# A change to a kernel

A Trainium2 kernel in raw Bass. Each change is traced through the code before it is run; then its result is given, and at the end why.

## The inputs

From the reference program:

~~~python
kernel_name = 'mk_xattn_ffn_d2_seqx_r8_28faa9'
~~~

The reference program's inputs, by name, type and shape:

~~~text
x: float32 [4, 512, 128]
ctx_1024: float32 [4, 77, 128]
mask_BxSxS2_ik0: int32 [4, 512, 77]
L0_xattn_fm_w: float32 [8, 8]
L0_xattn_fm_b: float32 [8]
L0_xattn_fc_w: float32 [128, 256]
L0_xattn_fc_b: float32 [128]
L0_ffn_gate_W: float32 [128, 8]
L0_ffn_W1: float32 [8, 128, 64]
L0_ffn_b1: float32 [8, 64]
L0_ffn_W2: float32 [8, 64, 128]
L0_ffn_b2: float32 [8, 128]
L0_ffn_Ws1: float32 [128, 64]
L0_ffn_bs1: float32 [64]
L0_ffn_Ws2: float32 [64, 128]
L0_ffn_bs2: float32 [128]
L0_ffn_route_scale: float32 []
L1_xattn_Wq: float32 [128, 128]
L1_xattn_bq: float32 [128]
L1_xattn_Wk: float32 [128, 128]
L1_xattn_bk: float32 [128]
L1_xattn_Wv: float32 [128, 128]
L1_xattn_bv: float32 [128]
L1_xattn_Wo: float32 [128, 128]
L1_xattn_bo: float32 [128]
L1_ffn_gate_w: float32 [8, 128]
L1_ffn_gate_up_w: float32 [8, 1024, 128]
L1_ffn_down_w: float32 [8, 128, 512]
~~~

## The kernel

This version passes the check below. Parts that the changes do not touch are left out, as marked.

~~~python
from contextlib import ExitStack
import concourse.bass as bass
from concourse import mybir
F32 = mybir.dt.float32
F32R = mybir.dt.float32r
BF16 = mybir.dt.bfloat16
I32 = mybir.dt.int32
ALU = mybir.AluOpType
ACT = mybir.ActivationFunctionType
AX = mybir.AxisListType
P = 128
NB, SEQ, D = 4, 512, 128
# ... lines 13 to 20 left out
E1, F1 = 8, 512
NT = NB * NI
CH = 2
ROWS = NT * P
NBLK = CH * NT + E1 - 1
EPS = 1e-5
BIG = 3.0e38
SCALE = float(D) ** -0.5
# ... lines 29 to 31 left out
def maxima(G, part):
# ... lines 33 to 36 left out
    elif G < 3 * NG - 1:
        b, n = NB - 1, NI * (G % NG + 1) + 2 * part
    else:
        return []
    return [(b, n), (b, n + 1)]
TURN_MAX = {NG - 1: 1, 2 * NG - 1: 2, 3 * NG - 2: 3}
TURN_KEYS = {2: 1, NG: 2, 2 * NG + 1: 3}
TURN_XN = {1: 2, NG + 1: 3}
EARLY = 2
# ... lines 46 to 53 stand in the diff
LOOP0 = 4
LOOP1 = LOOP0 + (NBLK - 1 - LOOP0) // UNROLL * UNROLL
def two_layer_kernel(nc, A, out):
    with ExitStack() as ctx:
        def sem(name):
            return ctx.enter_context(nc.semaphore(name))
        def sb(name, shape, dt=F32, at=ctx):
            return at.enter_context(nc.sbuf_tensor(name, shape, dt))
        ps = ctx.enter_context(nc.psum_tensor("ps", [P, 8, 512], F32))
        bank = [ps[:, i, :] for i in range(8)]
# ... lines 64 to 93 left out
        mask_i = sb("mask_i", [P, NB, NI * KEYS], I32)
# ... lines 95 to 98 left out
        iota8 = sb("iota8", [P, NT, E0])
        selG = sb("selG", [BR, 4, P], BF16)
        r_s = sb("r_s", [P, NT, E0])
        r_a = sb("r_a", [P, NT, E0])
        r_b = sb("r_b", [P, NT, E0])
        r_o1 = sb("r_o1", [P, NT, E0])
        r_o2 = sb("r_o2", [P, NT, E0])
        r_m = sb("r_m", [P, 6, NT])
# ... lines 107 to 110 left out
        l0 = ExitStack()
        qs = sb("qs", [P, NB, NG, SEQ], at=l0)
        qh = sb("qh", [P, 2, NG, SEQ], F32R, at=l0)
        kst = sb("kst", [P, NG, NB * KEYS + P - KEYS], at=l0)
        kb = sb("kb", [P, NB, NG, GK], F32R, at=l0)
        Vx = sb("Vx", [P, NB, NG * P], at=l0)
        ex = sb("ex", [P, RING, 2, SEQ], at=l0)
        oT = sb("oT", [P, 2, SEQ], at=l0)
        ctxT = sb("ctxT", [P, NB * KEYS], at=l0)
        pack0 = sb("pack0", [P, P + 2 + GH], at=l0)
# ... lines 121 to 124 left out
        bz = sb("bz", [P, 1], at=l0)
        warm = sb("warm", [P, 1], at=l0)
        KT = sb("KT", [P, NB * KEYS], at=l0)
        VT = sb("VT", [P, NB * KEYS], at=l0)
        mx = sb("mx", [P, 2, NI, HEADS], at=l0)
        mT = sb("mT", [HEADS, 2, SEQ], at=l0)
        rec = sb("rec", [P, 2, NI, GH], at=l0)
        on = sb("on", [P, 2, NI, HEADS * FD], at=l0)
        onT = sb("onT", [P, NI, 2, P], at=l0)
        l0.close()
        mlp = ExitStack()
        hraw = sb("hraw", [P, 2, SEQ], at=mlp)
        hg = sb("hg", [P, 2, 4, SEQ], at=mlp)
        hs = sb("hs", [P, 2, SEQ // 2], at=mlp)
# ... lines 139 to 148 stand in the diff
        xg = sb("xg", [P, XR, D])
        xghi = sb("xghi", [P, 2, P], F32R)
        xglo = sb("xglo", [P, 2, P], F32R)
        yb = sb("yb", [P, 2, D])
        sc = sb("sc", [P, 2, NI, KEYS])
        scm = sb("scm", [P, 2, NI])
        pr = sb("pr", [P, NB, NI, KEYS])
        prT = sb("prT", [KEYS, 2, SEQ])
        srec = sb("srec", [P, 2, NI])
        uphi = sb("uphi", [P, E1 * 2 * F1], F32R)
        dnT = sb("dnT", [P, E1 * F1])
        onehot = sb("onehot", [P, CH, NT, E1])
        wgt = sb("wgt", [P, CH, NT])
        cnt = sb("cnt", [P, NT + 1, E1], BF16)
        lower = sb("lower", [P, P], BF16)
        onesb = sb("onesb", [P, P], BF16)
# ... lines 165 to 173 stand in the diff
        m_nb = sb("m_nb", [P, E1])
        m_bb = sb("m_bb", [P, E1])
        m_ce = sb("m_ce", [P, E1])
        m_lt = sb("m_lt", [P, E1, E1])
# ... lines 178 to 192 stand in the diff
        xn_dram = nc.dram_tensor("xn_dram", (ROWS, D), F32, kind="Internal").ap()
        y_dram = nc.dram_tensor("y_dram", (CH * ROWS + NBLK * P, D), F32, kind="Internal").ap()
        XT3 = (5, 0, 5, 0)
        def load_sem(name):
            return sem("ld_" + name)
        ld_x = [load_sem(f"x{b}") for b in range(NB)]
        ld_l0, ld_ctx, ld_w, ld_small, ld_mask = (load_sem(n) for n in ("l0", "ctx", "w", "small", "mask"))
        ld_up = [load_sem(f"up{e}") for e in range(E1)]
        ld_dn = [load_sem(f"dn{e}") for e in range(E1)]
        stored = sem("stored")
        pool_ident, pool_const, pool_moe, pool_mask, pool_pad, pool_kb = (
            sem("pool_" + n) for n in ("ident", "const", "moe", "mask", "pad", "kb"))
        pool_rstd, pool_bias = sem("pool_rstd"), sem("pool_bias")
        dve_zero, pool_zero, pool_qh = sem("dve_zero"), sem("pool_zero"), sem("pool_qh")
        dve_link = sem("dve_link")
        dve_bz, pe_kz, act_kst, pe_vt, act_vx = (sem(n) for n in ("dve_bz", "pe_kz", "act_kst", "pe_vt", "act_vx"))
        pe_fold, dve_fold = sem("pe_fold"), sem("dve_fold")
        dve_mv, dve_xn, pe_xT, xT_ready = sem("dve_mv"), sem("dve_xn"), sem("pe_xT"), sem("act_xT")
        pe_z, act_qs = sem("pe_z"), sem("act_qs")
        pe_max, dve_max, pe_nmT, act_mT = (sem(n) for n in ("pe_max", "dve_max", "pe_nmT", "act_mT"))
        shifted = [[sem(f"shifted{h}{g}") for g in range(NG)] for h in range(2)]
        pe_sc, act_ex, pe_av, act_oT, pe_T, dve_on, pe_onT, act_onT, pe_fc = (
            sem(n) for n in ("pe_sc", "act_ex", "pe_av", "act_oT", "pe_T", "dve_on", "pe_onT", "act_onT", "pe_fc"))
        dve_x = sem("dve_x")
        pe_lg, act_lg, dve_g, pe_gT, dve_gT, pe_G, pe_h, act_h, dve_hg, pe_y = (
            sem(n) for n in ("pe_lg", "act_lg", "dve_g", "pe_gT", "dve_gT", "pe_G", "pe_h", "act_h", "dve_hg", "pe_y"))
        pe_s1, dve_s1, act_s1, pe_pT, act_pT, pe_o1 = (sem(n) for n in ("pe_s1", "dve_s1", "act_s1", "pe_pT", "act_pT", "pe_o1"))
        act_hi, dve_lo = sem("act_hi"), sem("dve_lo")
# ... lines 221 to 228 stand in the diff
        y_loaded = [sem(f"y_loaded{b}") for b in range(NB)]
        act_y, dve_y, dve_out = sem("act_y"), sem("dve_y"), sem("dve_out")
        x_dram = A["x"].rearrange("b (p i) d -> b p i d", p=P)
        out_dram = out.rearrange("b (p i) d -> b p i d", p=P)
        mask_dram = A["mask_BxSxS2_ik0"].rearrange("b (p i) k -> b p i k", p=P)
        xn_rows = xn_dram.rearrange("(p n) d -> p n d", p=P)
        y_rows = y_dram[0:CH * ROWS, :].rearrange("(p c n) d -> p c n d", p=P, c=CH)
        def row(name):
# ... lines 237 to 244 left out
        def _(sp):
# ... lines 246 to 280 left out
            for s in range(2):
                sp.wait_ge(scattered[s], 16 * ((NBLK - s + 1) // 2))
# ... lines 283 to 288 left out
        def wide(ap, *shape):
            return ap.to_broadcast(list(shape))
        @block.gpsimd
        def _(g):
            link = [0]
            def ordered(ins):
                link[0] += 1
                ins.then_inc(pool_const, 1)
                g.wait_ge(pool_const, link[0])
            def band(t, pattern, mult, width, base=0):
                ordered(g.affine_select(out=t, in_=t, compare_op=ALU.is_ge, fill=0.0, base=base,
                                        pattern=pattern, channel_multiplier=mult))
                ordered(g.affine_select(out=t, in_=t, compare_op=ALU.is_ge, fill=0.0, base=width - 1 - base,
                                        pattern=[[-s, n] for s, n in pattern], channel_multiplier=-mult))
            def layernorm_rstd(k, b):
                g.wait_ge(dve_mv, k * NB + b + 1)
                ordered(g.tensor_scalar(rstd[:, b, :], mv[:, b, :, 1], EPS, None, ALU.add))
                g.tensor_tensor(rstd[:, b, :], rstd[:, b, :], neghalf[:, :], ALU.pow).then_inc(pool_rstd, 1)
            ordered(g.memset(ident[:, :], 1.0))
            band(ident[:, :], [[-1, P]], 1, 1)
            g.tensor_copy(identb[:, :], ident[:, :]).then_inc(pool_ident, 1)
            ordered(g.memset(neghalf[:, :], -0.5))
            g.memset(Vx[:, :, :], 0.0)
            g.memset(kst[:, :, NB * KEYS:], 0.0).then_inc(pool_zero, 1)
            def spread_keys(b, g0, g1):
                n = g1 - g0
                g.tensor_tensor(kb[:, b, g0:g1, :].bitcast(F32R).rearrange("p g (j k) -> p g j k", j=GH),
                                wide(kst[:, g0:g1, b * KEYS:(b + 1) * KEYS].unsqueeze(2), P, n, GH, KEYS),
                                wide(maskJ[:, :].unsqueeze(1).unsqueeze(3), P, n, GH, KEYS), ALU.mult).then_inc(pool_kb, 1)
# ... lines 318 to 338 left out
            ordered(g.iota(iota8[:, :, :], pattern=[[0, NT], [-1, E0]], base=E0, channel_multiplier=0,
                           allow_small_or_imprecise_dtypes=True))
            for part in range(3):
                ordered(g.memset(selGt[:, part, :], 1.0))
                band(selGt[:, part, :], [[1, 4 * P]], -H0, H0, base=H0 * E0 * part)
            ordered(g.tensor_tensor(selGt[:, 0, :], selGt[:, 0, :], selGt[:, 1, :], ALU.add))
            ordered(g.tensor_tensor(selGt[:, 0, :], selGt[:, 0, :], selGt[:, 2, :], ALU.add))
            ordered(g.memset(selG[:, :, :], 0.0))
            ordered(g.tensor_copy(selG[0:3 * E0, :, :].rearrange("q c r -> q (c r)"), selGt[:, 0, :]))
            ordered(g.memset(g3[:, :, :, :], 0.0))
            ordered(g.memset(g3[:, :, :, 3 * E0:3 * E0 + 1], 1.0))
            g.wait_ge(ld_small, 16 * N_SMALL)
            ordered(g.tensor_copy(b2p[:, 0, :], b2[:, :]))
            ordered(g.tensor_tensor(b2r[:, :], b2[:, :], b2p[:, 0, :], ALU.subtract))
            ordered(g.tensor_copy(b2p[:, 1, :], b2r[:, :]))
            ordered(g.tensor_tensor(b2r[:, :], b2r[:, :], b2p[:, 1, :], ALU.subtract))
            ordered(g.tensor_copy(b2p[:, 2, :], b2r[:, :]))
            for t in range(3):
                ordered(g.tensor_copy(b2s[GR * t:GR * t + GR, :], b2p[GR * t:GR * t + GR, t, :]))
            ordered(g.tensor_tensor(onecol[:, :], identb[0:BR, FC_ROW:FC_ROW + 1],
                                    identb[0:BR, GR + FC_ROW:GR + FC_ROW + 1], ALU.add))
            g.tensor_tensor(onecol[:, :], onecol[:, :], identb[0:BR, 2 * GR + FC_ROW:2 * GR + FC_ROW + 1], ALU.add)\
# ... lines 361 to 364 left out
            ordered(g.tensor_scalar(maskb[:, :, :], mask_i[:, :, :], 0.0, -BIG, ALU.is_equal, ALU.mult))
# ... lines 366 to 369 left out
            g.tensor_tensor(maskb[:, :, :].rearrange("p b (i k) -> p b i k", i=NI),
                            maskb[:, :, :].rearrange("p b (i k) -> p b i k", i=NI),
                            wide(keyc[:, :].rearrange("p (b i k) -> p b i k", b=NB, i=1), P, NB, NI, KEYS), ALU.add)\
# ... lines 373 to 379 left out
            def const(t, value=None, **iota):
                if value is not None:
                    ordered(g.memset(t, value))
                else:
                    ordered(g.iota(t, allow_small_or_imprecise_dtypes=True, **iota))
            const(lower[:, :], 1.0)
            ordered(g.affine_select(out=lower[:, :], in_=lower[:, :], compare_op=ALU.is_gt, fill=0.0, base=0,
                                    pattern=[[1, P]], channel_multiplier=-1))
            const(onesb[:, :], 1.0)
            const(cnt[:, NT, :], 0.0)
            const(before[:, :, :], 1.0)
            ordered(g.affine_select(out=before[:, :, :], in_=before[:, :, :], compare_op=ALU.is_gt, fill=0.0, base=0,
                                    pattern=[[1, E1], [-1, E1]], channel_multiplier=0))
# ... lines 393 to 401 stand in the diff
                    g.wait_ge(pe_xg, k - XR + 1)
                g.indirect_dma_start(xg[:, k % XR, :], None, xn_dram,
                                     bass.IndirectOffsetOnAxis(ap=src_row[:, k:k + 1], axis=0)).then_inc(gathered[k % XR], 16)
            def scatter(k):
                g.wait_ge(dve_y1, k + 1)
# ... lines 407 to 422 stand in the diff
                scatter(k)
        @block.vector
        def _(v):
            link = [0]
            def step(ins):
                link[0] += 1
                ins.then_inc(dve_link, 1)
            def settle():
                v.wait_ge(dve_link, link[0])
# ... lines 432 to 441 left out
            def layernorm_apply(k, b):
                v.wait_ge(pool_rstd, k * NB + b + 1)
                for i in range(NI):
                    v.tensor_scalar(xn[:, b, i, :], x[:, b, i, :], mv[:, b, i, 0:1], rstd[:, b, i:i + 1],
                                    ALU.subtract, ALU.mult).then_inc(dve_xn, 1)
            def first_best(t0, t1, src, best, onehot_):
                t, n = slice(t0, t1), t1 - t0
                def w(i):
                    return wide(r_m[:, i, t].unsqueeze(2), P, n, E0)
                step(v.tensor_reduce(r_m[:, best, t], src[:, t, :], AX.X, ALU.max))
                settle()
                step(v.tensor_tensor(r_b[:, t, :], src[:, t, :], w(best), ALU.is_equal))
                settle()
                step(v.tensor_tensor(r_b[:, t, :], r_b[:, t, :], iota8[:, t, :], ALU.mult))
                settle()
                step(v.tensor_reduce(r_m[:, best + 1, t], r_b[:, t, :], AX.X, ALU.max))
                settle()
                step(v.tensor_tensor(onehot_[:, t, :], r_b[:, t, :], w(best + 1), ALU.is_equal))
                settle()
            def second_best(t0, t1):
                t = slice(t0, t1)
                step(v.scalar_tensor_tensor(out=r_a[:, t, :], in0=r_o1[:, t, :], scalar=-BIG, in1=r_s[:, t, :],
                                            op0=ALU.mult, op1=ALU.add))
                settle()
                first_best(t0, t1, r_a, 2, r_o2)
            def best_weights(t0, t1):
                m, t = r_m, slice(t0, t1)
                step(v.tensor_tensor(m[:, 4, t], m[:, 0, t], m[:, 2, t], ALU.add))
                settle()
                step(v.reciprocal(m[:, 5, t], m[:, 4, t]))
                settle()
                step(v.tensor_tensor(m[:, 0, t], m[:, 0, t], m[:, 5, t], ALU.mult))
                step(v.tensor_tensor(m[:, 2, t], m[:, 2, t], m[:, 5, t], ALU.mult))
                settle()
            def max_of(b, n):
# ... lines 477 to 480 left out
                v.tensor_reduce(mx[:, b % 2, i, GH * g:GH * g + GH],
                                bank[4 + n % 2][:, 0:GK].rearrange("p (j k) -> p j k", j=GH), AX.X, ALU.max).then_inc(dve_max, 1)
            def normalise(G):
# ... lines 484 to 488 left out
                step(v.reciprocal(rec[:, G % 2, :, :], o[:, :, :, FD]))
                settle()
                v.tensor_tensor(on[:, b % 2, :, GH * FD * g:GH * FD * (g + 1)].rearrange("p i (j f) -> p i j f", j=GH),
                                o[:, :, :, 0:FD], wide(rec[:, G % 2, :, :].unsqueeze(3), P, NI, GH, FD),
                                ALU.mult).then_inc(dve_on, 1)
            def fold(n):
                v.wait_ge(pe_fold, n + 1)
                if n < 2:
                    v.tensor_scalar((KT, VT)[n][:, :], bank[4][:, 0:NB * KEYS], bqkv[:, 1 + n:2 + n], None, ALU.add).then_inc(dve_fold, 1)
                elif n < 4:
                    v.tensor_copy((keyA, keyc)[n - 2][:, :], bank[4][:, 0:NB * KEYS]).then_inc(dve_fold, 1)
                else:
                    v.wait_ge(ld_small, 16 * N_SMALL)
                    v.tensor_tensor(Vo[:, :, 0:D], bank[4][0:KEYS, :].rearrange("k (b d) -> k b d", b=NB),
                                    wide(bo[0:KEYS, :].unsqueeze(1), KEYS, NB, D), ALU.add).then_inc(dve_fold, 1)
            def gate_scores(part, t0, t1):
                t = slice(t0, t1)
                v.wait_ge(act_lg, part + 1)
                step(v.tensor_scalar(r_s[:, t, :], r_s[:, t, :], 1.0, None, ALU.add))
                settle()
                step(v.reciprocal(r_s[:, t, :], r_s[:, t, :]))
                settle()
                step(v.tensor_scalar(r_s[:, t, :], r_s[:, t, :], route_scale[:, 0:1], None, ALU.mult))
                settle()
            def gate_parts(t0, t1):
                t, n = slice(t0, t1), t1 - t0
                step(v.tensor_tensor(r_o1[:, t, :], r_o1[:, t, :], wide(r_m[:, 0, t].unsqueeze(2), P, n, E0), ALU.mult))
                step(v.tensor_tensor(r_o2[:, t, :], r_o2[:, t, :], wide(r_m[:, 2, t].unsqueeze(2), P, n, E0), ALU.mult))
                settle()
                step(v.tensor_tensor(g3r[:, t, :], r_o1[:, t, :], r_o2[:, t, :], ALU.add))
# ... lines 519 to 528 left out
                v.tensor_copy(g3[:, t, 1:3, 0:3 * E0], wide(g3[:, t, 0:1, 0:3 * E0], P, n, 2, 3 * E0)).then_inc(dve_g, 1)
            def attention_out(b):
                v.wait_ge(pe_fc, b + 1)
                v.tensor_tensor(x[:, b, :, :].rearrange("p i d -> p (i d)"), bank[0 if b == NB - 2 else 7],
                                x[:, b, :, :].rearrange("p i d -> p (i d)"), ALU.add).then_inc(dve_x, 1)
# ... lines 534 to 537 left out
            v.tensor_tensor(bz[:, :], fmb, sgn, ALU.mult).then_inc(dve_bz, 1)
# ... lines 539 to 580 left out
            def gated(b, c):
# ... lines 582 to 586 left out
                v.tensor_tensor(hg[:, b % 2, c, :], hraw[:, n % 2, :], bank[3 + n % 2], ALU.mult).then_inc(dve_hg, 1)
            def moe_out(b):
                v.wait_ge(pe_y, b + 1)
                xs = x[:, b, :, :].rearrange("p (a i) d -> p a (i d)", a=2)
                v.tensor_tensor(xs, ps[:, 5:7, 0:2 * D], xs, ALU.add).then_inc(dve_x, 1)
                v.wait_ge(dve_x, NB + b + 1)
                layernorm_stats(b)
            def low_weights(e):
                cols = slice(2 * F1 * e, 2 * F1 * (e + 1))
                v.wait_ge(act_hi, e + 1)
                v.tensor_tensor(uplo[:, cols], uplo[:, cols].bitcast(F32), uphi[:, cols].bitcast(F32), ALU.subtract)\
# ... lines 598 to 604 left out
            first_best(NI, 2 * NI, r_s, 0, r_o1)
            gated(0, 1)
            attention_out(2)
            second_best(NI, 2 * NI)
            gated(0, 2)
            best_weights(NI, 2 * NI)
# ... lines 611 to 618 left out
            late = (EARLY * NI, NT)
            gate_scores(EARLY, *late)
            first_best(*late, r_s, 0, r_o1)
            second_best(*late)
            best_weights(*late)
# ... lines 624 to 639 left out
            def softmax_shift(b):
# ... lines 641 to 645 left out
                step(v.tensor_tensor(s, bank[1 + b % 2][:, 0:NI * KEYS].rearrange("p (i k) -> p i k", i=NI),
                                     maskb[:, b, :].rearrange("p (i k) -> p i k", i=NI), ALU.add))
                settle()
                step(v.tensor_reduce(scm[:, b % 2, :], s, AX.X, ALU.max))
                settle()
                v.scalar_tensor_tensor(out=s, in0=wide(scm[:, b % 2, :].unsqueeze(2), P, NI, KEYS), scalar=-BIG / 2,
                                       in1=s, op0=ALU.max, op1=ALU.subtract).then_inc(dve_s1, 1)
            def attention1_out(b):
                v.wait_ge(pe_o1, b + 1)
                o = ps[:, 6:8, 0:2 * (D + 1)].rearrange("p a (i d) -> p a i d", i=2)
                step(v.reciprocal(srec[:, b % 2, :].rearrange("p (a i) -> p a i", a=2), o[:, :, :, D]))
                settle()
                for t in range(NI):
                    ins = v.scalar_tensor_tensor(out=x[:, b, t, :], in0=o[:, t // 2, t % 2, 0:D], scalar=srec[:, b % 2, t:t + 1],
                                                 in1=x[:, b, t, :], op0=ALU.mult, op1=ALU.add)
# ... lines 661 to 679 left out
            attention1_out(2)
            layernorm_apply(3, 2)
            attention1_out(3)
            layernorm_apply(3, 3)
            low_weights(6)
            low_weights(7)
            v.wait_ge(pe_lg, EARLY + 2)
# ... lines 687 to 702 stand in the diff
            step(v.tensor_copy(m_n[:, :], rank[:, NT, :]))
            settle()
            step(v.tensor_tensor(m_cmp[:, :, :], wide(m_n[:, :].unsqueeze(2), P, E1, NT), iota_n[:, :, :], ALU.is_gt))
            settle()
            step(v.tensor_reduce(m_nb[:, :], m_cmp[:, :, :], AX.X, ALU.add))
            settle()
            step(v.tensor_tensor(m_lt[:, :, :], wide(m_nb[:, :].unsqueeze(1), P, E1, E1), before[:, :, :], ALU.mult))
            settle()
            step(v.tensor_reduce(m_bb[:, :], m_lt[:, :, :], AX.X, ALU.add))
            settle()
            step(v.tensor_tensor(m_ce[:, :], m_bb[:, :], m_nb[:, :], ALU.add))
            step(v.scalar_tensor_tensor(out=m_at[:, :, :], in0=wide(m_bb[:, :].unsqueeze(1), P, NT, E1), scalar=float(P),
                                        in1=rank[:, 0:NT, :], op0=ALU.mult, op1=ALU.add))
            settle()
            step(v.tensor_tensor(m_pe[:, :, :, :], onehot[:, :, :, :], wide(m_at[:, :, :].unsqueeze(1), P, CH, NT, E1), ALU.mult))
            settle()
            step(v.tensor_reduce(m_pos[:, :].rearrange("p (c t) -> p c t", c=CH), m_pe[:, :, :, :], AX.X, ALU.add))
            settle()
            step(v.tensor_copy(m_posi[:, 0, :], m_pos[:, :]))
            settle()
# ... lines 723 to 753 stand in the diff
            step(v.tensor_reduce(m_kf[:, :], m_k[:, :, :], AX.X, ALU.add))
            settle()
            step(v.tensor_scalar(m_kf[:, :], m_kf[:, :], float(E1 - 1), None, ALU.min))
            settle()
            step(v.tensor_copy(blk_e[:, :], m_kf[:, :]))
            end = NBLK - PACK + 3
            body = slice(LOOP0, end)
            step(v.tensor_copy(m_pack[:, body], m_kf[:, LOOP0 - 2:end - 2]))
            for j in range(1, PACK):
                settle()
                step(v.scalar_tensor_tensor(out=m_pack[:, body], in0=m_kf[:, LOOP0 - 2 + j:end - 2 + j],
                                            scalar=float(E1 ** j), in1=m_pack[:, body], op0=ALU.mult, op1=ALU.add))
            settle()
            v.tensor_copy(blk_es[:, body], m_pack[:, body]).then_inc(dve_hot, 1)
            def split_xg(k, s):
# ... lines 769 to 771 left out
                v.tensor_tensor(xglo[:, s, :], bank[7][:, 0:P], xghi[:, s, :].bitcast(F32), ALU.subtract).then_inc(dve_xg, 1)
            def gate_up(k, s, first=False):
# ... lines 774 to 776 left out
                v.tensor_tensor(hh[:, s, :], gl[:, s, :], bank[2 + s], ALU.mult).then_inc(dve_h, 1)
# ... lines 778 to 795 left out
            for k in range(LOOP1, NBLK - 1):
                block_step(k, k % 2)
            gate_up(NBLK - 1, (NBLK - 1) % 2)
            for k in range(NBLK - 3, NBLK):
                copy_y(k, k % 2)
            for b in range(NB):
                v.wait_ge(y_loaded[b], 16)
                for i in range(NI):
                    v.scalar_tensor_tensor(out=x[:, b, i, :], in0=yc[:, b, 0, i, :], scalar=wgt[:, 0, b * NI + i:b * NI + i + 1],
                                           in1=x[:, b, i, :], op0=ALU.mult, op1=ALU.add).then_inc(dve_y, 1)
                v.wait_ge(dve_y, (b + 1) * NI)
                v.wait_ge(act_y, (b + 1) * NI)
                v.tensor_tensor(x[:, b, :, :], x[:, b, :, :], yc[:, b, 1, :, :], ALU.add).then_inc(dve_out, 1)
        @block.scalar
        def _(s):
            def copy_xT(k, b, src):
                s.wait_ge(pe_xT, k * NB + b + 1)
                s.activation(xnT[:, b, :], src, ACT.Copy).then_inc(xT_ready, 1)
            s.wait_ge(ld_l0, 16)
            s.activation(warm[:, 0:1], fmb, ACT.Exp)
            s.wait_ge(dve_bz, 1)
            s.wait_ge(pe_kz, 1)
            def keys(g):
                s.activation(kst[:, g, 0:NB * KEYS], bank[3 + g][:, 0:NB * KEYS], ACT.Exp, bias=bz[:, 0:1], scale=sgn)\
                    .then_inc(act_kst, 1)
            def copy_vx(b):
                s.wait_ge(pe_vt, b + 1)
                s.activation(Vx[0:KEYS, b, :], bank[6 if b == 0 else 7][0:KEYS, :], ACT.Copy).then_inc(act_vx, 1)
            def queries(b, g0, n):
                s.wait_ge(pe_z, b + 1)
                s.activation(qs[:, b, g0:g0 + n, :], ps[:, g0:g0 + n, :], ACT.Exp, bias=bz[:, 0:1], scale=sgn).then_inc(act_qs, n)
            def copy_mT0(g):
# ... lines 828 to 830 left out
                s.activation(mT[0:GH, g % 2, :], bank[7][0:GH, :], ACT.Copy, scale=-1.0).then_inc(act_mT, 1)
            def copy_mT(b):
# ... lines 833 to 835 left out
                s.activation(mT[:, b % 2, :], bank[4][0:HEADS, :], ACT.Copy, scale=-1.0).then_inc(act_mT, 1)
            def copy_oT(G):
# ... lines 838 to 840 left out
                s.activation(oT[:, G % 2, :], bank[6], ACT.Copy).then_inc(act_oT, 1)
            def copy_onT(b, pair):
                s.wait_ge(pe_onT, b * NI + 2 * pair + 2)
                s.activation(onT[:, 2 * pair:2 * pair + 2, :, :].rearrange("p i a t -> p (i a t)"),
                             bank[7], ACT.Copy).then_inc(act_onT, 2)
# ... lines 846 to 859 left out
            def gate_exp(part, t0, t1):
                s.wait_ge(pe_lg, part + 1)
                s.activation(r_s[:, t0:t1, :],
                             bank[5 if part < EARLY else 0][:, t0 * E0:t1 * E0].rearrange("p (i e) -> p i e", i=t1 - t0),
                             ACT.Exp, scale=-1.0).then_inc(act_lg, 1)
            for G in range(STEPS):
# ... lines 866 to 872 left out
                if G < STEPS:
                    for h in range(2):
# ... lines 875 to 880 left out
                        s.activation(ex[0:KEYS, p % RING, :, :], ps[0:KEYS, 2 * h:2 * h + 2, :], ACT.Exp, scale=SCALE).then_inc(act_ex, 1)
# ... lines 882 to 902 left out
            def high_weights(e):
                cols = slice(2 * F1 * e, 2 * F1 * (e + 1))
                s.wait_ge(ld_up[e], 16)
                s.activation(uphi[:, cols], uplo[:, cols].bitcast(F32), ACT.Copy).then_inc(act_hi, 1)
            def gelu0(b, c):
                n = 5 * b + c
                s.wait_ge(pe_h, n + 1)
                if c < 4:
# ... lines 911 to 913 left out
                    s.activation(hraw[:, m % 2, :], bank[1 + n % 2], ACT.Gelu, bias=b1[:, c:c + 1]).then_inc(act_h, 1)
                else:
                    if b >= 2:
                        s.wait_ge(pe_y, b - 1)
                    s.activation(hs[:, b % 2, :], bank[1 + n % 2][:, 0:SEQ // 2], ACT.Gelu, bias=bs1[:, 0:1]).then_inc(act_h, 1)
            for b in range(NB):
                for c in range(5):
# ... lines 921 to 925 left out
                    if b == 1 and c in (0, 1):
                        copy_xT(1, EARLY + c, bank[0])
                    if b == 1 and c == 4:
                        gate_exp(EARLY, EARLY * NI, NT)
# ... lines 930 to 932 left out
            def softmax_exp(b):
                s.wait_ge(dve_s1, b + 1)
                s.activation(pr[:, b], sc[:, b % 2], ACT.Exp, scale=-SCALE).then_inc(act_s1, 1)
            def copy_probs(b):
# ... lines 937 to 939 left out
                s.activation(prT[:, b % 2, :], bank[3][0:KEYS, :], ACT.Copy).then_inc(act_pT, 1)
# ... lines 941 to 949 left out
            copy_xT(2, 3, bank[0])
            softmax_exp(2)
            copy_xT(3, 0, bank[XT3[0]])
            copy_probs(2)
            softmax_exp(3)
            copy_xT(3, 1, bank[XT3[1]])
            copy_probs(3)
# ... lines 957 to 965 stand in the diff
                    s.wait_ge(dve_h, k - 1)
                s.activation(gl[:, s_, :], bank[s_], ACT.Gelu).then_inc(act_gl, 1)
            def copy_hT(k, s_, first=False):
                s.wait_ge(pe_hT, k + 1)
                if not first:
                    s.wait_ge(pe_y1, k - 1)
                s.activation(hhT[:, s_, :, :].rearrange("p c t -> p (c t)"), bank[4], ACT.Copy).then_inc(act_hT, 1)
# ... lines 973 to 980 left out
            for k in range(LOOP1, NBLK):
                gelu(k, k % 2)
                copy_hT(k - 1, (k - 1) % 2)
            copy_hT(NBLK - 1, (NBLK - 1) % 2)
            s.wait_ge(dve_idx, 1)
            for b in range(NB):
                s.wait_ge(y_loaded[b], 16)
                for i in range(NI):
                    s.activation(yc[:, b, 1, i, :], yc[:, b, 1, i, :], ACT.Copy,
                                 scale=wgt[:, 1, b * NI + i:b * NI + i + 1]).then_inc(act_y, 1)
        @block.tensor
        def _(pe):
            def mm(out_, lhsT, rhs, start=True, stop=True):
                return pe.matmul(out_, lhsT, rhs, start=start, stop=stop, skip_group_check=True)
# ... lines 995 to 999 left out
            def spread(src, cols, n, bank0):
                for g in range(NG):
                    ins = mm(bank[bank0 + g][:, 0:n], Wz[R * g:R * g + R, :], src[R * g:R * g + R, cols])
# ... lines 1003 to 1007 left out
            def queries(b):
# ... lines 1009 to 1011 left out
                elif b >= 2:
                    pe.wait_ge(act_ex, 2 * (NG * (b - 2) + 3))
                spread(xnT[:, b, :], slice(0, SEQ), SEQ, 0).then_inc(pe_z, 1)
            def fill(n):
                for _ in range(n):
                    mm(bank[7], identb[:, :], wide(identb[:, :].unsqueeze(1), P, 4, P))
            def max_job(b, n):
# ... lines 1019 to 1022 left out
                elif n == 0:
# ... lines 1024 to 1030 left out
                mm(bank[4 + n % 2][:, 0:GK], qh[:, b % 2, g, i * P:(i + 1) * P], kb[:, b, g, :]).then_inc(pe_max, 1)
# ... lines 1032 to 1043 left out
            def scores(G):
# ... lines 1045 to 1048 left out
                elif g == NG - 1 and b + 2 < NB:
# ... lines 1050 to 1052 left out
                for j in range(GH):
                    rows = slice(R * j, R * j + R)
                    ins = mm(bank[j], kst[rows, g, b * KEYS:b * KEYS + P], qs[rows, b, g, :])
# ... lines 1056 to 1086 left out
            def turn_on(b, pair, dst):
                for i in range(2):
                    for a in range(2):
                        at = (2 * i + a) * P
# ... lines 1091 to 1101 left out
            def gate_logits(b, last, dst):
                pe.wait_ge(ld_small, 16 * N_SMALL)
                pe.wait_ge(xT_ready, NB + b + 1)
                for i in range(NI):
                    at = (b * NI + i) * E0
# ... lines 1107 to 1153 left out
            for G in range(STEPS):
# ... lines 1155 to 1201 left out
                if G == STEPS - 2:
                    pe.wait_ge(act_lg, 1)
                    transpose_xn(1, 1, bank[5])
            def turn_gates(b):
                pe.wait_ge(dve_g, min(b, EARLY) + 1)
                if b == 0:
                    pe.wait_ge(act_lg, EARLY)
# ... lines 1209 to 1228 left out
            def spread_gates(b, c):
# ... lines 1230 to 1236 left out
                mm(bank[3 + m % 2], selG[:, c, :], gT3[:, b, :]).then_inc(pe_G, 1)
# ... lines 1238 to 1283 left out
            pe.wait_ge(xT_ready, NB + EARLY + 1)
# ... lines 1285 to 1290 left out
            for e in range(EARLY, NB):
                gate_logits(e, e == NB - 1, bank[0])
            moe_out(0)
            for b in range(2, NB):
# ... lines 1295 to 1302 left out
                if b == NB - 1:
                    pe.wait_ge(act_lg, EARLY + 1)
                    transpose_xn(2, 0, bank[0])
                moe_out(b - 1)
            def scores1(b):
# ... lines 1308 to 1312 left out
                for i in range(NI):
                    o = bank[1 + b % 2][:, i * KEYS:(i + 1) * KEYS]
                    ins = mm(o, xnT[:, b, i * P:(i + 1) * P], keyA[:, b * KEYS:(b + 1) * KEYS])
# ... lines 1316 to 1328 left out
            def values1(b):
# ... lines 1330 to 1332 left out
                for t in range(NI):
                    pair, i = divmod(t, 2)
                    ins = mm(bank[6 + pair][:, i * (D + 1):(i + 1) * (D + 1)],
# ... lines 1336 to 1340 left out
            def expert_logits(b):
                pe.wait_ge(xT_ready, 3 * NB + b + 1)
                for i in range(NI):
                    at = (b * NI + i) * E1
                    ins = mm(bank[4][:, at:at + E1], xnT[:, b, i * P:(i + 1) * P], gate1)
# ... lines 1346 to 1371 left out
            pe.wait_ge(dve_x, 3 * NB)
            pe.wait_ge(pool_pad, 1)
            pe.wait_ge(dve_cnt, 1)
            rank = bank[6][:, 0:(NT + 1) * E1]
            mm(rank, lower[:, :], cnt[:, :, :].rearrange("p t e -> p (t e)"), True, False)
            for t in range(NT):
                left = NT - t
# ... lines 1379 to 1394 stand in the diff
                if not first:
                    pe.wait_ge(dve_xg, 2 * k)
                pe.transpose(bank[7][:, 0:P], xg[:, r, :], ident[:, :]).then_inc(pe_xg, 1)
            def experts(k):
                packed = pe.value_load(blk_es[0:1, bass.ds(k, 1)], min_val=0, max_val=E1 ** PACK - 1)
                return [((packed // E1 ** j) % E1) * F1 for j in range(PACK)]
            def up(k, s, e, first=False):
# ... lines 1402 to 1404 left out
                for a in range(2):
                    o = bank[2 * a + s]
                    cols = bass.ds(e * 2 + a * F1, F1)
                    mm(o, xghi[:, s, :], uphi[:, cols], True, False)
                    mm(o, xghi[:, s, :], uplo[:, cols], False, False)
                    ins = mm(o, xglo[:, s, :], uphi[:, cols], False, True)
# ... lines 1411 to 1418 left out
            def down(k, s, e, first=False):
# ... lines 1420 to 1422 left out
                for c in range(4):
                    ins = mm(bank[6][:, 0:D], hhT[:, s, c, :], dnT[:, bass.ds(e + c * P, P)], c == 0, c == 3)
                ins.then_inc(pe_y1, 1)
            def block_step(k, j, e, e2, first=False):
                s = j % 2
                up(k, s, e)
                turn_xg(k + 1, (j + 1) % XR)
# ... lines 1430 to 1454 left out
            last = NBLK - 1
# ... lines 1456 to 1517 left out
~~~

## The check

Each version is built for the chip and then run in the instruction-level simulator with its race detector on. The run must end, and the outputs must be finite and agree with the reference within bounds. A version can fail by a data race, a semaphore race, a deadlock, NaN or inf, wrong values, a read of memory that it has not written, or a refusal by the build. The simulator fills memory that was never written with NaN and refuses most reads of bytes that still belong to an earlier tile.

## Change 1, to the kernel above

~~~diff
--- before.py
+++ after.py
@@ -46,8 +46,9 @@
 GR = 32
 FC_ROW = 3 * E0 + 1
 BR = 3 * GR
-HOT_DVE = 27
-VAL_DVE = 8
+HOT_POOL = range(18, 24)
+HOT_ACT = range(24, 32)
+HOT_ORDER = [0, 1, 18, 24, 2, 3, 4, 25, 5, 6, 7, 19, 26, 8, 9, 10, 27, 11, 20, 12, 13, 28, 14, 15, 21, 29, 16, 17, 22, 30, 31, 23]
 XR = 4
 UNROLL = 8
 PACK = 6
@@ -139,10 +140,8 @@
         gT3 = sb("gT3", [BR, NB, SEQ], BF16, at=mlp)
         mlp.close()
         r_hot = sb("r_hot", [P, CH * NT, P], BF16)
-        b_val = sb("b_val", [P, CH * NT, 2, NBLK], BF16)
-        slots = ExitStack()
-        b_hot = sb("b_hot", [P, CH * NT, NBLK], BF16, at=slots)
-        slots.close()
+        dist = sb("dist", [P, 2, P], BF16)
+        b_hot = sb("b_hot", [P, CH * NT, NBLK], BF16)
         gl = sb("gl", [P, 2, F1])
         hh = sb("hh", [P, 2, F1])
         hhT = sb("hhT", [P, 2, 4, P])
@@ -165,9 +164,10 @@
         before = sb("before", [P, E1, E1])
         iota_n = sb("iota_n", [P, E1, NT])
         iota_k = sb("iota_k", [P, NBLK])
+        iota_kb = sb("iota_kb", [P, NBLK], BF16)
         iota_r = sb("iota_r", [P, P], BF16)
-        tile_q = sb("tile_q", [P, CH * NT], BF16)
-        p_one = sb("p_one", [P, 1])
+        token = sb("token", [P, CH * NT])
+        minus = sb("minus", [P, CH * NT])
         pad_row = sb("pad_row", [P, NBLK])
         m_n = sb("m_n", [P, E1])
         m_cmp = sb("m_cmp", [P, E1, NT])
@@ -178,15 +178,16 @@
         m_at = sb("m_at", [P, NT, E1])
         m_pos = sb("m_pos", [P, CH * NT])
         m_posi = sb("m_posi", [P, 3, CH * NT], I32)
-        m_posf = sb("m_posf", [P, 2, CH * NT])
+        m_posf = sb("m_posf", [P, CH * NT])
+        m_blk = sb("m_blk", [P, CH * NT], BF16)
         m_pe = sb("m_pe", [P, CH, NT, E1])
         m_k = sc[0:1, :, :, :].rearrange("p s i k -> p (s i k)")[:, 0:NBLK * E1].rearrange("p (k e) -> p k e", e=E1)
         m_kf = sb("m_kf", [1, NBLK])
         blk_e = sb("blk_e", [1, NBLK], I32)
         m_pack = sb("m_pack", [1, NBLK])
         blk_es = sb("blk_es", [1, NBLK + PACK], I32)
-        inv = sb("inv", [P, 2, NBLK])
-        row_f = sb("row_f", [P, 3, NBLK])
+        row_i = sb("row_i", [P, 4, NBLK], I32)
+        row_f = sb("row_f", [P, NBLK])
         src_row = sb("src_row", [P, NBLK], I32)
         dst_row = sb("dst_row", [P, NBLK], I32)
         yc = dnT[:, :].rearrange("p (b c i d) -> p b c i d", b=NB, c=CH, i=NI)
@@ -221,8 +222,8 @@
         dve_cnt, pe_rank, dve_hot, pe_inv, dve_idx = (sem(n) for n in ("dve_cnt", "pe_rank", "dve_hot", "pe_inv", "dve_idx"))
         pe_xg, dve_xg, pe_up, act_gl, dve_h, pe_hT, act_hT, pe_y1, dve_y1 = (
             sem(n) for n in ("pe_xg", "dve_xg", "pe_up", "act_gl", "dve_h", "pe_hT", "act_hT", "pe_y1", "dve_y1"))
-        dve_posf, dve_bhot, dve_rhot, pool_rhot = (sem(n) for n in ("dve_posf", "dve_bhot", "dve_rhot", "pool_rhot"))
-        dve_bval, act_bval, pool_bval = (sem(n) for n in ("dve_bval", "act_bval", "pool_bval"))
+        dve_posf, dve_bhot, dve_rhot, pool_rhot, act_rhot, act_dist, dve_src = (
+            sem(n) for n in ("dve_posf", "dve_bhot", "dve_rhot", "pool_rhot", "act_rhot", "act_dist", "dve_src"))
         xn_stored = sem("xn_stored")
         gathered = [sem(f"gathered{r}") for r in range(XR)]
         scattered = [sem("scattered0"), sem("scattered1")]
@@ -393,9 +394,13 @@
             const(iota_n[:, :, :], pattern=[[0, E1], [P, NT]], base=0, channel_multiplier=0)
             const(iota_k[:, :], pattern=[[1, NBLK]], base=0, channel_multiplier=0)
             const(iota_r[:, :], pattern=[[1, P]], base=0, channel_multiplier=0)
-            const(tile_q[:, :], pattern=[[1, CH * NT]], base=0, channel_multiplier=0)
-            const(p_one[:, :], pattern=[[0, 1]], base=1, channel_multiplier=1)
-            g.iota(pad_row[:, :], pattern=[[P, NBLK]], base=CH * ROWS + CH * NT, channel_multiplier=1,
+            const(iota_kb[:, :], pattern=[[1, NBLK]], base=0, channel_multiplier=0)
+            const(token[:, 0:1], pattern=[[0, 1]], base=P, channel_multiplier=1)
+            ordered(g.tensor_scalar(token[:, 0:1], token[:, 0:1], 1.0 / 64, None, ALU.mult))
+            for w in (1, 2, 4, 8, 16):
+                ordered(g.tensor_scalar(token[:, w:2 * w], token[:, 0:w], float(2 ** w), None, ALU.mult))
+            ordered(g.tensor_scalar(minus[:, :], token[:, :], -1.0, None, ALU.mult))
+            g.iota(pad_row[:, :], pattern=[[P, NBLK]], base=CH * ROWS, channel_multiplier=1,
                    allow_small_or_imprecise_dtypes=True).then_inc(pool_pad, 1)
             def gather(k):
                 if k >= XR:
@@ -407,16 +412,15 @@
                 g.indirect_dma_start(y_dram, bass.IndirectOffsetOnAxis(ap=dst_row[:, k:k + 1], axis=0),
                                      yb[:, k % 2, :], None).then_inc(scattered[k % 2], 16)
             g.wait_ge(dve_posf, 1)
-            for n in range(HOT_DVE, CH * NT):
-                if n == HOT_DVE + 2:
-                    g.wait_ge(dve_bhot, 1)
-                    g.tensor_tensor(b_val[:, VAL_DVE:, 0, :], b_hot[:, VAL_DVE:, :],
-                                    wide(tile_q[:, VAL_DVE:].unsqueeze(2), P, CH * NT - VAL_DVE, NBLK), ALU.mult).then_inc(pool_bval, 1)
-                g.tensor_scalar(r_hot[:, n, :], iota_r[:, :], m_posf[:, 0, n:n + 1], None, ALU.is_equal).then_inc(pool_rhot, 1)
-            g.wait_ge(dve_idx, 1)
+            for n in HOT_POOL:
+                g.tensor_scalar(r_hot[:, n, :], iota_r[:, :], m_posf[:, n:n + 1], token[:, n:n + 1],
+                                ALU.is_equal, ALU.mult).then_inc(pool_rhot, 1)
+            g.wait_ge(dve_src, 1)
             g.wait_ge(xn_stored, 16 * NB)
             for k in range(NBLK):
                 gather(k)
+                if k == XR + 2:
+                    g.wait_ge(dve_idx, 1)
                 if k >= XR + 2:
                     scatter(k - XR - 2)
             for k in range(NBLK - XR - 2, NBLK):
@@ -687,16 +691,34 @@
             lg = bank[4][:, 0:NT * E1].rearrange("p (i e) -> p i e", i=NT)
             step(v.tensor_reduce(r_m[:, 0, :], lg, AX.X, ALU.max))
             settle()
-            v.tensor_tensor(r_a[:, :, :], lg, wide(r_m[:, 0, :].unsqueeze(2), P, NT, E1), ALU.subtract).then_inc(dve_g, 1)
-            v.wait_ge(act_lg, EARLY + 2)
-            first_best(0, NT, r_s, 0, r_o1)
-            second_best(0, NT)
-            best_weights(0, NT)
+            step(v.tensor_tensor(r_a[:, :, :], lg, wide(r_m[:, 0, :].unsqueeze(2), P, NT, E1), ALU.subtract))
+            settle()
+            def chosen(src, onehot_):
+                step(v.scalar_tensor_tensor(out=r_b[:, :, :], in0=src, scalar=0.0, in1=iota8[:, :, :],
+                                            op0=ALU.is_equal, op1=ALU.mult))
+                settle()
+                step(v.tensor_reduce(r_m[:, 1, :], r_b[:, :, :], AX.X, ALU.max))
+                settle()
+                step(v.tensor_tensor(onehot_[:, :, :], r_b[:, :, :], wide(r_m[:, 1, :].unsqueeze(2), P, NT, E1), ALU.is_equal))
+                settle()
+            chosen(r_a[:, :, :], r_o1)
+            step(v.scalar_tensor_tensor(out=r_a[:, :, :], in0=r_o1[:, :, :], scalar=-BIG, in1=r_a[:, :, :],
+                                        op0=ALU.mult, op1=ALU.add))
+            settle()
+            v.tensor_reduce(r_m[:, 2, :], r_a[:, :, :], AX.X, ALU.max).then_inc(dve_g, 1)
+            v.wait_ge(dve_g, EARLY + 2)
+            step(v.tensor_tensor(r_s[:, :, :], r_a[:, :, :], wide(r_m[:, 2, :].unsqueeze(2), P, NT, E1), ALU.subtract))
+            settle()
+            chosen(r_s[:, :, :], r_o2)
             v.tensor_tensor(cnt[:, 0:NT, :], r_o1[:, :, :], r_o2[:, :, :], ALU.add).then_inc(dve_cnt, 1)
             step(v.tensor_copy(onehot[:, 0, :, :], r_o1[:, :, :]))
             step(v.tensor_copy(onehot[:, 1, :, :], r_o2[:, :, :]))
-            step(v.tensor_copy(wgt[:, 0, :], r_m[:, 0, :]))
-            step(v.tensor_copy(wgt[:, 1, :], r_m[:, 2, :]))
+            v.wait_ge(act_lg, EARLY + 2)
+            step(v.tensor_scalar(r_m[:, 4, :], r_m[:, 3, :], 1.0, None, ALU.add))
+            settle()
+            step(v.reciprocal(wgt[:, 0, :], r_m[:, 4, :]))
+            settle()
+            step(v.tensor_tensor(wgt[:, 1, :], r_m[:, 3, :], wgt[:, 0, :], ALU.mult))
             rank = bank[6][:, 0:(NT + 1) * E1].rearrange("p (t e) -> p t e", e=E1)
             v.wait_ge(pool_pad, 1)
             v.wait_ge(pe_rank, 1)
@@ -723,31 +745,30 @@
             step(v.tensor_scalar(m_posi[:, 1, :], m_posi[:, 0, :], P - 1, None, ALU.bitwise_and))
             step(v.tensor_scalar(m_posi[:, 2, :], m_posi[:, 0, :], 7, None, ALU.logical_shift_right))
             settle()
-            v.tensor_copy(m_posf[:, :, :], m_posi[:, 1:3, :]).then_inc(dve_posf, 1)
+            v.tensor_copy(m_posf[:, :], m_posi[:, 1, :]).then_inc(dve_posf, 1)
+            step(v.tensor_copy(m_blk[:, :], m_posi[:, 2, :]))
+            settle()
+            v.tensor_tensor(b_hot[:, :, :], wide(m_blk[:, :].unsqueeze(2), P, CH * NT, NBLK),
+                            wide(iota_kb[:, :].unsqueeze(1), P, CH * NT, NBLK), ALU.is_equal).then_inc(dve_bhot, 1)
             v.wait_ge(dve_posf, 1)
-            v.tensor_tensor(b_hot[:, :, :], wide(m_posf[:, 1, :].unsqueeze(2), P, CH * NT, NBLK),
-                            wide(iota_k[:, :].unsqueeze(1), P, CH * NT, NBLK), ALU.is_equal).then_inc(dve_bhot, 1)
-            v.wait_ge(dve_bhot, 1)
-            v.tensor_tensor(b_val[:, 0:VAL_DVE, 0, :], b_hot[:, 0:VAL_DVE, :],
-                            wide(tile_q[:, 0:VAL_DVE].unsqueeze(2), P, VAL_DVE, NBLK), ALU.mult).then_inc(dve_bval, 1)
-            for n in range(HOT_DVE):
-                v.tensor_scalar(r_hot[:, n, :], iota_r[:, :], m_posf[:, 0, n:n + 1], None, ALU.is_equal).then_inc(dve_rhot, 1)
+            for n in range(HOT_POOL[0]):
+                v.tensor_scalar(r_hot[:, n, :], iota_r[:, :], m_posf[:, n:n + 1], token[:, n:n + 1],
+                                ALU.is_equal, ALU.mult).then_inc(dve_rhot, 1)
             v.wait_ge(pe_inv, 1)
-            step(v.tensor_copy(inv[:, :, :], bank[7][:, 0:2 * NBLK].rearrange("p (a k) -> p a k", a=2)))
-            settle()
-            q, u, row, t0, t1 = inv[:, 0, :], inv[:, 1, :], row_f[:, 0, :], row_f[:, 1, :], row_f[:, 2, :]
-            step(v.tensor_scalar(t0, q, float(NT), -float(NT), ALU.is_ge, ALU.mult))
-            step(v.scalar_tensor_tensor(out=row, in0=u, scalar=float(NT), in1=q, op0=ALU.mult, op1=ALU.add))
-            step(v.scalar_tensor_tensor(out=t1, in0=u, scalar=0.0, in1=pad_row[:, :], op0=ALU.is_equal, op1=ALU.mult))
-            settle()
-            step(v.scalar_tensor_tensor(out=t0, in0=row, scalar=-float(NT), in1=t0, op0=ALU.add, op1=ALU.add))
-            step(v.scalar_tensor_tensor(out=row, in0=u, scalar=float(NT), in1=row, op0=ALU.mult, op1=ALU.add))
-            settle()
-            step(v.scalar_tensor_tensor(out=t1, in0=row, scalar=-float(CH * NT), in1=t1, op0=ALU.add, op1=ALU.add))
-            settle()
-            step(v.tensor_scalar(src_row[:, :], t0, 0.0, None, ALU.max))
-            settle()
-            v.tensor_copy(dst_row[:, :], t1).then_inc(dve_idx, 1)
+            found = bank[5][:, 0:NBLK]
+            bits = found.bitcast(I32)
+            high, low, dhigh, dlow = (row_i[:, i, :] for i in range(4))
+            step(v.tensor_scalar(high, bits, 12, (P - 1) * NT, ALU.logical_shift_right, ALU.bitwise_and))
+            step(v.tensor_scalar(low, bits, 23, NT - 1, ALU.logical_shift_right, ALU.bitwise_and))
+            settle()
+            v.tensor_tensor(src_row[:, :], high, low, ALU.bitwise_or).then_inc(dve_src, 1)
+            step(v.tensor_scalar(dhigh, bits, 11, (P - 1) * CH * NT, ALU.logical_shift_right, ALU.bitwise_and))
+            step(v.tensor_scalar(dlow, bits, 23, CH * NT - 1, ALU.logical_shift_right, ALU.bitwise_and))
+            step(v.scalar_tensor_tensor(out=row_f[:, :], in0=found, scalar=0.0, in1=pad_row[:, :], op0=ALU.is_equal, op1=ALU.mult))
+            settle()
+            step(v.tensor_tensor(dhigh, dhigh, dlow, ALU.bitwise_or))
+            settle()
+            v.tensor_tensor(dst_row[:, :], dhigh, row_f[:, :], ALU.add).then_inc(dve_idx, 1)
             step(v.tensor_tensor(m_k[:, :, :], wide(m_ce[0:1, :].unsqueeze(1), 1, NBLK, E1),
                                  wide(iota_k[0:1, :].unsqueeze(2), 1, NBLK, E1), ALU.is_le))
             settle()
@@ -957,9 +978,24 @@
             copy_xT(3, 2, bank[XT3[2]])
             copy_xT(3, 3, bank[XT3[3]])
             s.wait_ge(dve_g, EARLY + 2)
-            s.activation(r_s[:, :, :], r_a[:, :, :], ACT.Exp).then_inc(act_lg, 1)
-            s.wait_ge(dve_bhot, 1)
-            s.activation(b_val[:, :, 1, :], b_hot[:, :, :], ACT.Copy, scale=p_one[:, 0:1]).then_inc(act_bval, 1)
+            s.activation(r_m[:, 3, :], r_m[:, 2, :], ACT.Exp).then_inc(act_lg, 1)
+            def distance(i):
+                n = HOT_ACT[i]
+                if i >= 2:
+                    s.wait_ge(act_rhot, i - 1)
+                s.activation(dist[:, i % 2, :], iota_r[:, :], ACT.Square, bias=m_posf[:, n:n + 1], scale=-1.0).then_inc(act_dist, 1)
+            def hot_rows(i):
+                n = HOT_ACT[i]
+                s.wait_ge(act_dist, i + 1)
+                s.activation(r_hot[:, n, :], dist[:, i % 2, :], ACT.Relu, bias=token[:, n:n + 1], scale=minus[:, n:n + 1])\
+                    .then_inc(act_rhot, 1)
+            s.wait_ge(pool_pad, 1)
+            s.wait_ge(dve_posf, 1)
+            distance(0)
+            for i in range(1, len(HOT_ACT)):
+                distance(i)
+                hot_rows(i - 1)
+            hot_rows(len(HOT_ACT) - 1)
             def gelu(k, s_, first=False):
                 s.wait_ge(pe_up, k + 1)
                 if not first:
@@ -1379,16 +1415,15 @@
                 ins = mm(rank[:, (t + 1) * E1:].rearrange("p (t e) -> p t e", e=E1), onesb[:, :],
                          wide(cnt[:, t:t + 1, :], P, left, E1), False, t == NT - 1)
             ins.then_inc(pe_rank, 1)
-            pe.wait_ge(dve_bval, 1)
-            pe.wait_ge(pool_bval, 1)
-            pe.wait_ge(act_bval, 1)
-            for n in range(CH * NT):
-                if n < HOT_DVE:
+            pe.wait_ge(dve_bhot, 1)
+            for n in HOT_ORDER:
+                if n in HOT_ACT:
+                    pe.wait_ge(act_rhot, n - HOT_ACT[0] + 1)
+                elif n in HOT_POOL:
+                    pe.wait_ge(pool_rhot, n - HOT_POOL[0] + 1)
+                else:
                     pe.wait_ge(dve_rhot, n + 1)
-                else:
-                    pe.wait_ge(pool_rhot, n - HOT_DVE + 1)
-                ins = mm(bank[7][:, 0:2 * NBLK], r_hot[:, n, :], b_val[:, n, :, :].rearrange("p a k -> p (a k)"),
-                         n == 0, n == CH * NT - 1)
+                ins = mm(bank[5][:, 0:NBLK], r_hot[:, n, :], b_hot[:, n, :], n == HOT_ORDER[0], n == HOT_ORDER[-1])
             ins.then_inc(pe_inv, 1)
             def turn_xg(k, r, first=False):
                 pe.wait_ge(gathered[r], (k - r) * (16 // XR) + 16)
~~~

### Trace

1. Hunks in order.
 - Constants: HOT_POOL 18..23, HOT_ACT 24..31, HOT_ORDER.
 - Tiles: b_val goes, dist and b_hot become plain tiles. New: iota_kb, token, minus, m_blk, row_i; m_posf and row_f are reshaped.
 - Semaphores: three bval ones go; act_rhot, act_dist, dve_src come.
 - Pool: token constants, pad_row base, six r_hot rows, gather behind dve_src, dve_idx wait moved.
 - Vector: routing via `chosen`, weights from one Exp, bf16 b_hot, 18 r_hot rows, integer decode from bank 5.
 - Scalar: Exp on r_m row 3, Square/Relu pairs.
 - Tensor: 32 matmuls in HOT_ORDER into bank 5.

2. Does the token carry both fields? Column 0 is (128+p)/64 = 2(1+p/128): biased exponent 128, top seven mantissa bits p. Doubling with w=1,2,4,8,16 gives column n = column 0 times 2^n: n=1 has exponent 129, n=17 is column 1 times 2^16 with 145, n=31 has 159. Columns 0..31 are all written, each step under `ordered`. Eight significant bits fit bf16 exactly.

3. Decode. For p=5, n=17: bits = (145<<23)|(5<<16). `>>12 & 127*16` gives 80 and `>>23 & 15` gives 145&15 = 1, so src is 81, matching row p*16+t in `"(p n) d -> p n d"`. Destination: `>>11 & 127*32` = 160, 145&31 = 17, total 177 = p*32+c*16+t. For p=127, n=31: src 2047, dst 4095. Empty slot: bits 0, src 0, dst 0+pad_row. The new base CH*ROWS = 4096 gives 4096+128k+p, at most 9087 for NBLK=39, the last row of y_dram. The old base's extra 32 cancelled a -32 in the removed formula.

4. Is each PSUM element a single token? r_hot holds token at the slot row, b_hot a 1 at the block, and positions are unique, so one product plus zeros is exact. Start is n=0, stop n=23. HOT_ORDER has 32 entries: 0..17, 18..23 and 24..31 each once. Within each producer they ascend, and waits top out at dve_rhot 18, pool_rhot 6, act_rhot 8, equal to the increments issued.

5. Scalar rows. `Square` with scale -1 and bias m_posf gives (pos-r)^2; in bf16 0 and 1 stay exact and larger values stay above 1. Relu(token - token*d): d=0 gives token, d=1 gives 0, d>=4 is negative and gives 0. Its size stays near 2^47, no overflow. All pointer operands are [P,1] F32, and the immediates are legal.

6. Is dist reused too soon? distance(0), distance(1), hot_rows(0) waiting act_dist 1, distance(2) waiting act_rhot 1, hot_rows(1) waiting act_dist 2. Last: distance(7) waits act_rhot 6, which hot_rows(5), issued before it, supplies; then hot_rows(6) and hot_rows(7) wait 7 and 8. Both directions close without a cycle.

7. Who orders the constants? Pool waits for each `ordered` result before the iota that raises pool_pad. Vector waits pool_pad before rank; Scalar waits pool_pad and dve_posf. Pool itself waits dve_posf. PE waits dve_bhot and each r_hot count. m_blk is settled before b_hot. Blocks 0..38 are exact in bf16.

8. Routing numerics. r_a is zero at the maximum. `chosen` picks the largest iota8 among zeros, hence the first index. Masking adds -3e38 there, finite. The second maximum goes to r_m row 2, r_s is zero at it, and the second onehot follows. Weights 1/(1+e) and e/(1+e), with e = exp(l2-l1), equal the old normalised pair.

9. Do Vector and Scalar collide in r_m? After dve_g reaches 4, Scalar reads row 2 and writes row 3. Vector meanwhile reads row 2 and writes row 1, then after act_lg 4 reads row 3 and writes row 4. Earlier Vector writes of row 3 were settled before the dve_g increment. r_s is no longer Scalar's at this point. wgt row 0 is settled before row 1 reads it. cnt is still raised after both onehots.

10. Bank 5. Earlier contents are transposes for copy_xT(3,0) and (3,2) by XT3; PE's expert_logits waits xT_ready up to 3*NB+4 before the matmuls. Later printed PE users: up writes banks 2a+s (0..3), turn_xg bank 7, down bank 6, and Scalar's copy_hT reads bank 4. Gathers now begin at dve_src while Vector still reads `found`, so turn_xg(0) can run then, but into bank 7, not 5. Vector reads are held by pe_inv.

11. Decode hazards. high and low are settled before the OR. dhigh and dlow are other rows of row_i, settled before their OR and again before the add. The add mixes int32 and F32 below 2^24, exact. Each instruction has one PSUM input; the PSUM reads are 4-byte. Shift and AND form an all-bitwise pair, which the Trainium skill describes as raw-bit operation.

12. Pool sequence. Gathers 0..3 need dve_src and xn_stored; gathers 4,5,6 wait pe_xg 1,2,3. Vector reaches dve_idx and dve_hot without a Pool wait, so PE can advance. After gather(6) comes the dve_idx wait, then scatter(0), so dst_row is complete before any scatter. For k=7..38 the pattern is unchanged. No cycle appears.

13. b_val 4992 bytes is replaced by dist 512 and b_hot 2496, so gl and the tiles after it up to iota_k start 1984 bytes lower; space is no issue. From the printed tiles, mlp is 4096+16384+2048+4096 = 26624 bytes. r_hot, dist and b_hot fall in hraw/hg; their writes follow dve_posf, which depends on layer 1 logits after PE finished moe_out, so old readers are done. xghi moves from 27520 to 25536, onto gT3, but is written only in the expert loop. sc starts near 28608, still past mlp.

14. Do shifted constants, uphi and dnT meet a different layer-0 tile before its last read? Pool's waits at lines 373 to 379 and the loads at 246 to 280 are left out. Nothing printed shows a new overlap unguarded. This remains the residual risk.

15. Weighing. Encoding, counts, banks and handshakes close. The riskiest new access is the gather starting while Vector still reads the PSUM result; the move to bank 5 closes it. The forecast is a pass, with the hidden overlay waits as the main doubt.

Verdict before the run: it passes the check (chance of passing: 82 in 100).

### Result

The version passed the check. It also gave the right result on a Trainium2 chip.

## Why change 1 passed

A near version failed with a data race:

~~~text
PsumBankConflict: PSUM bank conflict (core 0): PE WRITE(ps) and the earlier DVE READ(ps) both use PSUM bank 7, partitions 0-31, and nothing orders them: the earlier instruction is DVE instruction #497 and engine PE is only synchronized with DVE instructions through #494.
Prior Instruction I-1533 : DVE TensorScalarPtr out=[dt.float32@row_f_set:[[39, 128], [1, 39]]] in=[dt.float32@ps_set+3584:[[4096, 128], [1, 39]], 0, dt.float32@pad_row_set:[[39, 128], [1, 39]]] op0=AluOpType.is_equal reverse0=False op1=AluOpType.mult reverse1=False apply_transpose=False is_tensor_scalar_addr=False is_scalar_tensor_tensor=True is_tensor_tensor_scan=False negate_second_output=False  update:S[dve_link]++1
[cut]
~~~

From that version to this one:

~~~diff
--- before.py
+++ after.py
@@ -756,5 +756,5 @@
                                 ALU.is_equal, ALU.mult).then_inc(dve_rhot, 1)
             v.wait_ge(pe_inv, 1)
-            found = bank[7][:, 0:NBLK]
+            found = bank[5][:, 0:NBLK]
             bits = found.bitcast(I32)
             high, low, dhigh, dlow = (row_i[:, i, :] for i in range(4))
@@ -1424,5 +1424,5 @@
                 else:
                     pe.wait_ge(dve_rhot, n + 1)
-                ins = mm(bank[7][:, 0:NBLK], r_hot[:, n, :], b_hot[:, n, :], n == HOT_ORDER[0], n == HOT_ORDER[-1])
+                ins = mm(bank[5][:, 0:NBLK], r_hot[:, n, :], b_hot[:, n, :], n == HOT_ORDER[0], n == HOT_ORDER[-1])
             ins.then_inc(pe_inv, 1)
             def turn_xg(k, r, first=False):
~~~

The risk is the early gather. `g.wait_ge(dve_src, 1)` lets Pool fetch rows while Vector is still decoding `found`: the `dhigh` and `dlow` extractions and the `row_f` compare all read PSUM after `dve_src` rises. A landed gather lets the tensor queue pass `pe.wait_ge(gathered[r], ...)` and run `pe.transpose(bank[7][:, 0:P], ...)`. Nothing printed makes the first transpose wait for `dve_idx`.

`found = bank[5][:, 0:NBLK]`, with the matching matmul output, keeps the result out of the transpose's bank. The printed `up` and `down` use banks 0 to 3 and 6.

The near version kept both in `bank[7]`. Its message names DVE #497, the compare against `pad_row`, and says PE is synchronized only through #494. That is likely the OR into `src_row`, which increments `dve_src`; the two extractions between them make the count fit. The PE write is likely the first `turn_xg` transpose; the message does not identify it.

The rule comes from the message and the Trainium skill's PSUM page: two engines on one bank and quadrant need an order. In the passing kernel before the change, Vector copied bank 7 into `inv`, and gathers waited for `dve_idx`, raised after that copy.

The trace in hindsight. Step 10 decided the case: it saw that gathers start while Vector still reads `found`, that `turn_xg` writes bank 7, and that the result sits in bank 5. Step 15 names the same access as the riskiest. Recounted: the p=5, n=17 token decodes to 81 and 177; the last padding row is 9087 of 9088 rows; HOT_ORDER has 32 entries, split 18, 6 and 8; `gl` starts 1984 bytes lower. Step 14 rested on left-out waits and loads. The simulator pass settles that doubt for the checker only; the separate chip run gave the right result but does not prove every overlay ordered. Step 10's list of bank users also depended partly on left-out lines.

To carry over. When a consumer is released by an earlier semaphore than before, list the PSUM reads still issued after that increment and check that the released chain does not write their bank and quadrant.
